# A change to a kernel

A Trainium2 kernel in raw Bass. Each change is traced through the code before it is run; then its result is given, and at the end why.

## The inputs

From the reference program:

~~~python
kernel_name = 'mk_decoder_postln_d2_seqx_r4_f9eee0'
~~~

The reference program's inputs, by name, type and shape:

~~~text
x: float32 [8, 256, 256]
ctx_1024: float32 [8, 256, 256]
_lenS2: int32 [8]
mask_Bx1x1xS2_if1: int32 [8, 1, 1, 256]
L0_attn_proj_q: float32 [8, 256, 128]
L0_attn_proj_k: float32 [256, 128]
L0_attn_proj_v: float32 [256, 128]
L0_attn_proj_o: float32 [8, 256, 128]
L0_xattn_W: float32 [256, 256]
L0_xattn_b: float32 [256]
L0_ffn_ln1_w: float32 [256]
L0_ffn_ln2_w: float32 [256]
L0_ffn_wq: float32 [256, 256]
L0_ffn_wk: float32 [256, 256]
L0_ffn_wv: float32 [256, 256]
L0_ffn_wo: float32 [256, 256]
L0_ffn_gate_w: float32 [8, 256]
L0_ffn_w1: float32 [8, 512, 256]
L0_ffn_w2: float32 [8, 256, 512]
L0_ffn_w3: float32 [8, 512, 256]
L1_attn_a: float32 [256]
L1_attn_b: float32 [256]
L1_attn_w_out: float32 [256, 256]
L1_attn_b_out: float32 [256]
L1_xattn_Wv: float32 [256, 256]
L1_xattn_bv: float32 [256]
L1_xattn_Wk: float32 [256, 256]
L1_xattn_bk: float32 [256]
L1_xattn_Wq: float32 [256, 256]
L1_xattn_bq: float32 [256]
L1_xattn_Wo: float32 [256, 256]
L1_xattn_bo: float32 [256]
L1_ffn_Wr: float32 [256, 8]
L1_ffn_br: float32 [8]
L1_ffn_W1: float32 [8, 256, 1024]
L1_ffn_b1: float32 [8, 1024]
L1_ffn_W2: float32 [8, 1024, 256]
L1_ffn_b2: float32 [8, 256]
~~~

## The kernel

This version passes the check below. Parts that the changes do not touch are left out, as marked.

~~~python
from contextlib import ExitStack
import concourse.bass as bass
from concourse import mybir
F32 = mybir.dt.float32
I32 = mybir.dt.int32
U32 = mybir.dt.uint32
ALU = mybir.AluOpType
ACT = mybir.ActivationFunctionType
AX = mybir.AxisListType
P = 128
B = 8
S = 256
D = 256
T2 = S // P
D2 = D // P
H0 = 8
HM = 16
HD = D // HM
E = 8
# ... lines 20 to 22 left out
FT1 = F1 // P
# ... lines 24 to 28 left out
NEG1 = -1e20
U_A = H0 + 1 + HM
U_C = HM
# ... lines 32 to 34 left out
def build(nc, A, out):
    with ExitStack() as ctx:
        def sb(name, shape, dt=F32):
            return ctx.enter_context(nc.sbuf_tensor("s_" + name, shape, dt))
        def sem(name):
            return ctx.enter_context(nc.semaphore(name))
# ... lines 41 to 43 left out
        bank = [ctx.enter_context(nc.psum_tensor(f"bank{i}", [P, 2, 256], F32)) for i in range(8)]
        sc_ps = bank[0:2]
        pt_ps = bank[2:4]
        W_BANK = (bank[4], bank[7])
        F_BANK = (bank[5], bank[6])
# ... lines 49 to 59 left out
        w3 = sb("w3", [P, E, D2, F0])
        w2 = sb("w2", [P, E, FT0, D])
        cw = wq0[:].rearrange("p a (c n) -> p (a c) n", n=D)
        wv1, wk1, wq1, wo1 = (cw[:, 2 * i:2 * i + 2, :] for i in range(4))
        wout = wx
        wr = sb("wr", [P, D2, E])
# ... lines 66 to 82 left out
        bout, bo1, bv1 = bx, ln2w, sb("bv1", [P, D])
        ah = sb("ah", [P, D2])
        av = sb("av", [P, D2])
        bvec = sb("bvec", [P, D2])
        bq1 = sb("bq1", [P, D2])
        bk1 = sb("bk1", [P, D2])
        bke = sb("bke", [P, D2])
        bko = sb("bko", [P, D2])
        br1 = sb("br1", [1, E])
# ... lines 92 to 95 left out
        cT = act_tile("cT")
# ... lines 97 to 100 left out
        probs = [act_tile(f"probs{i}") for i in range(3)]
# ... lines 102 to 105 left out
        xb = act_tile("xb")
# ... lines 107 to 110 left out
        QTm = act_tile("QTm")
        KTe = act_tile("KTe")
        KTo = act_tile("KTo")
        VmP = sb("VmP", [P, T2, D + HD])
        Vm = VmP[:, :, 0:D]
        On = act_tile("On")
        h = act_tile("h")
        n2 = act_tile("n2")
        nmax = sb("nmax", [P, 4, T2])
        rs0 = sb("rs0", [P, 3, T2])
        rr0 = sb("rr0", [P, 3, T2])
        rsm = sb("rsm", [P, T2, HM])
        rrm = sb("rrm", [P, T2, HM])
# ... lines 124 to 130 stand in the diff
        hF = wo0[:].rearrange("p h n -> p (h n)").rearrange("p (f n) -> p f n", n=S)
        mask_i = sb("mask_i", [P, S], I32)
        mask1 = sb("mask1", [P, S])
        class Norm:
# ... lines 135 to 141 left out
        nA, nC, nF = Norm("na"), Norm("nc"), Norm("nf")
# ... lines 143 to 188 left out
        msum = sb("msum", [P, D2])
        lr = sb("lr", [1, E])
        lmx = sb("lmx", [1, 8])
        lmi = sb("lmi", [1, 8], U32)
        x3, x3T, yT, x4, x4T, x5, x5T = x1, tT, nT, x2, xT, h, n2
        qF, kFe, kFo, vF = QTm, KTe, KTo, Vm
        rF, xF = wqm, wkm
# ... lines 196 to 200 left out
        consts = sem("consts")
# ... lines 202 to 204 left out
        cT_in = sem("cT_in")
        w_filled = [sem("w_filled0"), sem("w_filled1")]
        w_copied = [sem("w_copied0"), sem("w_copied1")]
        f_filled = [sem("f_filled0"), sem("f_filled1")]
        f_copied = [sem("f_copied0"), sem("f_copied1")]
        scores = sem("scores")
        smax = sem("smax")
# ... lines 212 to 214 left out
        turned = sem("turned")
# ... lines 216 to 246 left out
        y_out = [sem("y_out0"), sem("y_out1")]
        gi = sem("gi")
        yk_in = sem("yk_in")
# ... lines 250 to 261 stand in the diff
        pick_ok = sem("pick_ok")
        ex_in = sem("ex_in")
        f_r = sem("f_r")
        f_out = sem("f_out")
        out_done = sem("out_done")
        def need(eng, s, n):
            if isinstance(n, int) and n <= 0:
                return
            eng.wait_ge(s, n)
        def apart(eng):
            eng.nop(nofuse=True)
        class Work:
            def __init__(self, banks, filled, copied, per, base):
                self.banks, self.filled, self.copied, self.per, self.base = banks, filled, copied, per, base
            def ps(self, i):
                return self.banks[i % 2]
            def n(self, b, i):
                return b * self.per[i % 2] + (self.base[i % 2] + i // 2)
            def free(self, eng, b, i):
                need(eng, self.copied[i % 2], self.n(b, i))
            def full(self, eng, b, i):
                need(eng, self.filled[i % 2], self.n(b, i) + 1)
            def out(self, eng, b, i):
                need(eng, self.copied[i % 2], self.n(b, i) + 1)
            def fill(self, ins, i):
                ins.then_inc(self.filled[i % 2], 1)
            def copy(self, ins, i):
                ins.then_inc(self.copied[i % 2], 1)
        (CTXW, ATTN0, X1T, XATT, N1T, QM, KM, VM) = range(8, 16)
        HEADS0 = 16
        WA = Work(W_BANK, w_filled, w_copied, (12, 12), (0, 0))
        (OMT, PROJ, N2T, LOGIT, RANK) = range(5, 10)
        F_FIRST = Work(F_BANK, f_filled, f_copied, (5, 5), (0, 0))
        F_NEXT = Work(F_BANK, f_filled, f_copied, (5, 5), (-2, -3))
# ... lines 296 to 306 stand in the diff
        def _(sp):
            for t, name in ((wq0, "wq0"), (wk0, "wk0"), (wv0, "wv0")):
                sp.dma_start(t[:], A[name]).then_inc(w0_in, 16)
            sp.dma_start(xT[:], A["xT"][0]).then_inc(xT_in, 16)
            sp.dma_start(cT[:], A["cT"][0]).then_inc(cT_in, 16)
            sp.dma_start(x[:], A["x"][0]).then_inc(x_in, 16)
            sp.dma_start(lens_i[:], A["lens"].partition_broadcast(P)).then_inc(const_in, 16)
            sp.dma_start(bx[:], A["bx"].partition_broadcast(P)).then_inc(const_in, 16)
            sp.dma_start(ln2w[:], A["ln2w"].partition_broadcast(P)).then_inc(const_in, 16)
            sp.dma_start(bv1[:], A["bv1"].partition_broadcast(P)).then_inc(const_in, 16)
            for t, name in ((ln1w, "ln1w"), (av, "a"), (bvec, "b"), (bq1, "bq1"), (bk1, "bk1"), (br1, "br1"),
                            (wr, "wr")):
                sp.dma_start(t[:], A[name]).then_inc(const_in, 16)
            for t, name in ((wo0, "wo0"), (wx, "wx"), (wqm, "wqm"), (wkm, "wkm"), (wvm, "wvm"), (wom, "wom"),
                            (wg, "wg")):
                sp.dma_start(t[:], A[name]).then_inc(wA_in, 16)
            def residual_out(b):
                sp.wait_ge(hx_ok, b + 1)
                sp.dma_start(hx_d[bass.ds(b, 1)].rearrange("e p n -> p (e n)"),
                             xb[:].rearrange("p a b -> p (a b)")).then_inc(hx_out, 16)
            def loads(b, first, last):
                if not last:
                    FA(b).full(sp, b, 4)
                    sp.dma_start(xT[:], A["xT"][bass.ds(b + 1, 1)].rearrange("e p a n -> p (e a) n")).then_inc(xT_in, 16)
# ... lines 331 to 351 left out
            sp.dma_start(bo1[:], A["bo1"].partition_broadcast(P)).then_inc(wC_in, 16)
# ... lines 353 to 355 left out
            def slot_load(t, p, first):
# ... lines 357 to 361 left out
                sp.dma_start(xg[p], rows_d[bass.ds(row, P)]).then_inc(xg_in[p], 16)
            def slot_store(t, p):
                s = 2 * t + p
                sp.wait_ge(b_ys, s + 1)
                sp.dma_start(y_d[bass.ds(s * P, P)], yo[p]).then_inc(y_out[p], 16)
            for p in range(2):
                slot_load(0, p, True)
            with sp.Fori(0, SLOTS // 2 - 1) as t:
                for p in range(2):
                    slot_load(t + 1, p, False)
                    slot_store(t, p)
            for p in range(2):
                slot_store(SLOTS // 2 - 1, p)
# ... lines 375 to 394 stand in the diff
                sp.dma_start(W1s, A["W1"][bass.ds(e, 1)].rearrange("e p a n -> p (e a) n")).then_inc(ex_in, 16)
                sp.dma_start(W2s, A["W2"][bass.ds(e, 1)].rearrange("e p a n -> p (e a) n")).then_inc(ex_in, 16)
                sp.dma_start(b1s[:], A["b1"][bass.ds(e, 1)].rearrange("e p n -> p (e n)")).then_inc(ex_in, 16)
                sp.dma_start(b2s[:], A["b2"][bass.ds(e, 1)].rearrange("b n -> (b n)").partition_broadcast(P)).then_inc(ex_in, 16)
# ... lines 399 to 413 stand in the diff
        def _(g):
            g.memset(ident[:], 0.0).then_inc(cv, 1)
            g.memset(upper[:], 1.0).then_inc(cv, 1)
            g.memset(ones[:], 1.0).then_inc(consts, 1)
            g.memset(half[:], -0.5).then_inc(consts, 1)
            g.memset(run[:], 0.0).then_inc(consts, 1)
            g.wait_ge(cv, 2)
            g.affine_select(out=ident[:], in_=ident[:], compare_op=ALU.not_equal, fill=1.0, base=0,
                            pattern=[[-1, P]], channel_multiplier=1).then_inc(consts, 1)
            g.affine_select(out=upper[:], in_=upper[:], compare_op=ALU.is_gt, fill=0.0, base=0,
                            pattern=[[1, P]], channel_multiplier=-1).then_inc(consts, 1)
            big = dict(allow_small_or_imprecise_dtypes=True)
            g.iota(ki[:], [[1, S]], base=0, channel_multiplier=0, **big).then_inc(consts, 1)
            g.iota(qi[:], [[P, T2]], base=0, channel_multiplier=1, **big).then_inc(consts, 1)
            g.iota(ei[:], [[1, E]], base=0, channel_multiplier=0, **big).then_inc(consts, 1)
            g.iota(ebase[:], [[REG, E]], base=0, channel_multiplier=0, **big).then_inc(consts, 1)
            g.iota(thr[:], [[P, TOK // P]], base=0, channel_multiplier=0, **big).then_inc(consts, 1)
            g.iota(si[:], [[1, SLOTS]], base=0, channel_multiplier=0, **big).then_inc(consts, 1)
            g.iota(pidx[:], [[1, 1]], base=0, channel_multiplier=1, **big).then_inc(consts, 1)
# ... lines 433 to 435 left out
            def root(n, k):
                g.wait_ge(n.var, k)
                g.tensor_tensor(n.rstd[:], n.ve[:], half[:], ALU.pow).then_inc(n.root, 1)
            pc = sb("pc", [P, 1])
            qn = sb("qn", [P, T2])
            def end(b):
# ... lines 442 to 483 left out
            def gather(b):
                need(g, comb, b)
                need(g, yk_in, 64 * b)
                g.tensor_copy(gidx[:], yu_all[:, bass.ds(b, 1), :].rearrange("p b n -> p (b n)")).then_inc(gi, 1)
                g.wait_ge(gi, b + 1)
                apart(g)
                for t in range(T2):
                    for k in range(2):
# ... lines 492 to 513 stand in the diff
                need(g, f_out, b)
                for t in range(T2):
                    ins = g.tensor_tensor(rF[:, t, :], x5[:, t, :], b2s[:], ALU.add)
                ins.then_inc(f_r, 1)
                root(nF, b + 1)
            for p in range(2):
                g.wait_ge(y_out[p], 16 * (SLOTS // 2))
# ... lines 521 to 531 stand in the diff
                a.wait_ge(smax, nm)
                for t in range(T2):
                    ins = a.activation(dst[:, t, :], src[:, t, :], ACT.Exp, bias=bias[:, t:t + 1], scale=scale,
                                       accum_out=acc(t))
                ins.then_inc(expd, 1)
            def copy_f(b, i):
                FA(b).full(a, b, i)
                ps = FA(b).ps(i)
                if i > 0:
                    ins = a.activation(QT[:, 2 * i - 2:2 * i, :], ps[:], ACT.Copy)
                else:
# ... lines 543 to 554 stand in the diff
            def copy_w(W, b, i, dst):
                W.full(a, b, i)
                W.copy(a.activation(dst, W.ps(i)[:], ACT.Copy), i)
            for i in range(5):
                copy_f(0, i)
            def end(b, i):
# ... lines 561 to 567 left out
            def layer0(b, first, last):
                for i in range(H0 + 3):
                    if i < H0:
                        u = U_A * b + i
                        if i >= 3:
                            a.wait_ge(turned, u - 2)
# ... lines 574 to 592 left out
                for t in range(D2):
                    ins = a.activation(nT[:, t, :], WA.ps(N1T)[:, t, :], ACT.Copy, scale=ln1w[:, t:t + 1])
                WA.copy(ins, N1T)
                WA.full(a, b, QM)
                WA.copy(a.activation(QTm[:], WA.ps(QM)[:], ACT.Copy, scale=1.0 / SQM), QM)
# ... lines 598 to 610 stand in the diff
            layer0(0, True, False)
            with a.Fori(1, B - 1) as b:
                layer0(b, False, False)
# ... lines 614 to 617 left out
            a.activation(ah[:], av[:], ACT.Tanh).then_inc(consts, 1)
            def slot(s, p, first):
# ... lines 620 to 622 left out
                a.activation(xgT[p], bank[p][:, 0, :].rearrange("p (t n) -> p t n", t=2), ACT.Copy).then_inc(b_xs, 1)
# ... lines 624 to 627 left out
            def slot_out(s, p, first):
# ... lines 629 to 631 left out
                a.activation(hidT[p], bank[6][:].rearrange("p a (c n) -> p (a c) n", n=P), ACT.Copy).then_inc(b_ts, 1)
# ... lines 633 to 640 left out
            slots(1)
            with a.Fori(2, SLOTS // 2) as t:
# ... lines 643 to 689 stand in the diff
                return pe.matmul(o, l, rh, start=(k == 0), stop=(k == n - 1))
            def proj(b, i):
                FA(b).free(pe, b, i)
# ... lines 693 to 705 left out
            def turn(W, b, i, src):
                W.free(pe, b, i)
                for t in range(T2):
                    for d in range(D2):
                        ins = pe.transpose(W.ps(i)[:, d, t * P:(t + 1) * P], src[:, t, d * P:(d + 1) * P], ident[:])
                W.fill(ins, i)
            def lin(W, b, i, lT, rh, n=D):
                W.free(pe, b, i)
                for t in range(T2):
                    for d in range(D2):
                        ins = mm(W.ps(i)[:, t, 0:n], lT[:, d, t * P:(t + 1) * P], rh[:, d, :], d, D2)
                W.fill(ins, i)
            def linT(W, b, i, w, xt):
                W.free(pe, b, i)
                for o in range(D2):
                    for d in range(D2):
                        ins = mm(W.ps(i)[:, o, :], w[:, d, o * P:(o + 1) * P], xt[:, d, :], d, D2)
                W.fill(ins, i)
            def turn_probs(src, k, u, ringed):
                if ringed:
                    pe.wait_ge(turned_sb, u - 1)
                for t in range(T2):
# ... lines 728 to 734 stand in the diff
                            pe.wait_ge(expd if W is WA else smax, u_of(i) - 1)
                        j, p0 = i // 8, 32 * ((i % 8) // 2)
                        kk = (ke, ko)[i % 2]
                        for t in range(T2):
                            ins = mm(sc_ps[i % 2][:, t, :], q[p0:p0 + 32, j, t * P:(t + 1) * P], kk[p0:p0 + 32, j, :], 0, 1)
                        ins.then_inc(scores, 1)
                    if 2 <= i < HM + 2:
                        k = i - 2
                        pe.wait_ge(expd, u_of(k) + 1)
# ... lines 744 to 749 stand in the diff
                            for j in range(4):
                                k = 4 * g + j
                                ins = mm(W.ps(i0 + 2 * g)[32 * j:32 * j + 32, 0, :],
                                         VmP[:, m, k * HD:k * HD + 32], ring[k % len(ring)][:, m, :], m, T2)
                        W.fill(ins, i0 + 2 * g)
# ... lines 755 to 762 left out
            pe.wait_ge(consts, 12)
# ... lines 764 to 768 left out
            def end(b, i):
# ... lines 770 to 792 left out
            def layer0(b, first, last):
# ... lines 794 to 841 left out
                pe.wait_ge(expd, u(H0) + 1)
                turn_probs(probs[2], 0, 0, False)
                pe.wait_ge(turned_sb, u(H0) + 1)
# ... lines 845 to 848 left out
                linT(WA, b, QM, wqm, nT)
                linT(WA, b, KM, wkm, nT)
                lin(WA, b, VM, nT, wvm)
                WA.out(pe, b, KM)
                WA.out(pe, b, VM)
# ... lines 854 to 860 stand in the diff
            layer0(B - 1, False, True)
            for i in (0, 2, 6, 8):
                end(B, i)
# ... lines 864 to 912 left out
                slot_up(2 * t + 1, 1, False)
                slot_down(2 * t, 0, False)
# ... lines 915 to 975 stand in the diff
            v.wait_ge(consts, 12)
            idv = ident[:].rearrange("p (g two n) -> p g two n", two=2, n=HD)
            v.tensor_reduce(even[:], idv[:, :, 0, :], AX.XY, ALU.add).then_inc(consts, 1)
            v.tensor_reduce(odd[:], idv[:, :, 1, :], AX.XY, ALU.add).then_inc(consts, 1)
            v.wait_ge(consts, 14)
            v.wait_ge(const_in, 16 * 11)
            v.tensor_scalar(bke[:], bk1[:], even[:, 0:1], None, ALU.mult)
            v.tensor_scalar(bko[:], bk1[:], odd[:, 0:1], None, ALU.mult).then_inc(consts, 1)
            def finish_norm(n, k, src, dst, done, mean=True):
                v.wait_ge(n.root, k + 1)
                for t in range(T2):
                    if mean:
                        ins = v.tensor_scalar(dst[:, t, :], src[:, t, :], n.mv[:, t, 0:1], n.rstd[:, t:t + 1],
                                              ALU.subtract, ALU.mult)
                    else:
                        ins = v.tensor_scalar(dst[:, t, :], src[:, t, :], n.rstd[:, t:t + 1], None, ALU.mult)
                ins.then_inc(done, 1)
            def stats(n, k, ks, src):
                for t in range(T2):
                    ins = v.bn_stats(n.st[:, t, :], src[:, t, :])
                ins.then_inc(n.stats, 1)
                v.wait_ge(n.stats, k + 1)
                apart(v)
                for t in range(T2):
                    ins = v.bn_aggr(n.mv[:, t, :], n.st[:, t, :])
                ins.then_inc(n.mean, 1)
                v.wait_ge(n.mean, ks + 1)
                v.tensor_scalar(n.ve[:], n.mv[:, :, 1], EPS, None, ALU.add).then_inc(n.var, 1)
# ... lines 1004 to 1029 left out
            def head_out(W, b, i0, g, n, ue):
                v.wait_ge(expd, ue)
                hs = slice(4 * g, 4 * g + 4)
                v.reciprocal(rrm[:, :, hs], rsm[:, :, hs]).then_inc(inv_m, 1)
                v.wait_ge(inv_m, 4 * n + (g + 1))
                i = i0 + 2 * g + 1
                W.full(v, b, i)
                for t in range(T2):
                    ins = v.tensor_tensor(On[:, t, 64 * g:64 * g + 64].rearrange("p (h n) -> p h n", n=HD),
                                          W.ps(i)[:, t, 0:P].rearrange("p (h n) -> p h n", n=32)[:, :, 0:HD],
                                          rrm[:, t, hs].unsqueeze(2).broadcast_to([P, 4, HD]), ALU.mult)
                W.copy(ins, i)
# ... lines 1042 to 1213 left out
            v.tensor_reduce(yf[:], ymul[:].rearrange("p t k e -> p (t k) e"), AX.X, ALU.add).then_inc(route_pos, 1)
            v.wait_ge(route_pos, 3 * B + 3)
            link(v.tensor_copy(yu_all[:].rearrange("p b n -> p (b n)"), yf[:]))
            def slot(s, p, first):
# ... lines 1218 to 1220 left out
                v.tensor_tensor(hid[p], bank[3 + 2 * p][:].rearrange("p a b -> p (a b)"), gate[p], ALU.mult).then_inc(b_hid, 1)
# ... lines 1222 to 1233 left out
                slot(2 * t + 1, 1, False)
                slot_y(t, 0, False)
            slots(1)
# ... lines 1237 to 1255 stand in the diff
                v.wait_ge(comb1, 2 * b + 1)
                for t in range(T2):
                    ins = v.scalar_tensor_tensor(r[:, t, :], yk[0][:, t, :], pk[:, t, 0:1], x[:, t, :], ALU.mult, ALU.add)
                ins.then_inc(comb1, 1)
                v.wait_ge(comb1, 2 * b + 2)
                for t in range(T2):
# ... lines 1262 to 1314 stand in the diff
        return np.asarray(w).reshape(2, P, -1).transpose(1, 0, 2)
    def a(name):
        return np.asarray(inputs[name])
    def turned(x):
        return x.reshape(B, S, 2, P).transpose(0, 3, 2, 1)
# ... lines 1320 to 1344 left out
        "wout": tiled(a("L1_attn_w_out").T),
        "bout": a("L1_attn_b_out"),
        "wv1": tiled(a("L1_xattn_Wv")),
        "wk1": tiled(a("L1_xattn_Wk")),
        "wq1": tiled(a("L1_xattn_Wq")),
        "wo1": tiled(a("L1_xattn_Wo")),
# ... lines 1351 to 1354 left out
        "wr": tiled(a("L1_ffn_Wr")),
# ... lines 1356 to 1362 left out
def kernel(**inputs):
# ... lines 1364 to 1366 left out
    arrays, A = {}, {}
    for name, v in lay(inputs).items():
        arrays[f"in_{name}"] = v
        A[name] = nc.dram_tensor(f"in_{name}", v.shape, mybir.dt.from_np(v.dtype), kind="ExternalInput").ap()
# ... lines 1371 to 1374 left out
~~~

## The check

Each version is built for the chip and then run in the instruction-level simulator with its race detector on. The run must end, and the outputs must be finite and agree with the reference within bounds. A version can fail by a data race, a semaphore race, a deadlock, NaN or inf, wrong values, a read of memory that it has not written, or a refusal by the build. The simulator fills memory that was never written with NaN and refuses most reads of bytes that still belong to an earlier tile. The race detector takes semaphore waits and drains, with what follows from them, as order. Queue order serves between TensorE's matmuls and transposes, except in the row-tile case below; on another engine it does not order a compute instruction's write after an earlier compute instruction's read, whatever the distance. It also counts as data races, when nothing orders them, two engines on one PSUM bank and 32-partition quadrant, reads included; two matmuls from different row tiles of one tiling mode into one bank and quadrant; and two Pool instructions in which different Q7 cores both read or both write the same 16 partitions, the cores being counted from each operand's start partition. A wait on an engine's compute instruction covers its earlier compute instructions. Most reads of SBUF or PSUM bytes last written under another tensor's name are refused, padding included.

## Change 1, to the kernel above

~~~diff
--- before.py
+++ after.py
@@ -124,7 +124,10 @@
         W1s = QT[:].rearrange("p h n -> p (h n)").rearrange("p (t f) -> p t f", t=D2)
         ring0 = [probsT[i][:] for i in range(2)] + [OT[:, 2 * i:2 * i + 2, :] for i in range(4)]
         ring1 = [w1[:, i, :, 0:S] for i in range(6)]
-        OTq = r
+        OTq0, OTq1 = r, w3[:, 0, :, 0:S]
+        oT = w3[:, 1, :, 0:S]
+        r5 = w3[:, 2, :, 0:S]
+        x4b = w3[:, 3, :, 0:S]
         W2s = OT[:].rearrange("p h n -> p (h n)").rearrange("p (f d) -> p f d", d=D)
         b1s = sb("b1s", [P, FT1])
         b2s = sb("b2s", [P, D])
@@ -250,12 +253,12 @@
         hx_in = sem("hx_in")
         comb1 = sem("comb1")
         comb = sem("comb")
-        c_r = sem("c_r")
         x3_ok = sem("x3_ok")
         scan_ok = sem("scan_ok")
         x4_ok = sem("x4_ok")
         x5_ok = sem("x5_ok")
-        cb = sem("cb")
+        x3b_ok = sem("x3b_ok")
+        x4b_ok = sem("x4b_ok")
         mi_in = sem("mi_in")
         mask1_ok = sem("mask1_ok")
         rt1 = sem("rt1")
@@ -296,11 +299,19 @@
         F_LAST = Work(F_BANK, f_filled, f_copied, (5, 5), (-5, -5))
         def FA(b):
             return F_NEXT if not isinstance(b, int) or 0 < b < B else F_FIRST if b == 0 else F_LAST
-        (K1, V1, X3T, SSM, X4T, Q1) = range(6)
-        HEADS1 = 6
-        (O1T, PROJ1, X5T, ROUTE) = range(14, 18)
-        WC = Work(W_BANK, w_filled, w_copied, (9, 9), (12 * B, 12 * B))
-        FC = Work(F_BANK, f_filled, f_copied, (3, 2), (5 * B, 5 * B))
+        (O1T, PROJ1, X3T, SSM, X5T, ROUTE, X4T, UP, K1, Q1, DOWN, V1) = (0, 1, 2, 3, 4, 5, 6, 7, 11, 12, 13, 14)
+        HEADS1 = 0
+        WC = Work(W_BANK, w_filled, w_copied, (4, 4), (12 * B, 12 * B))
+        BEGIN = (X3T, SSM, X4T, K1, Q1, V1)
+        END = (O1T, PROJ1, X5T, ROUTE, UP, UP + 1, UP + 2, UP + 3, DOWN)
+        class Bodies(Work):
+            def n(self, b, i):
+                if not isinstance(b, int):
+                    return b * self.per[i % 2] + (self.n(1, i) - self.per[i % 2])
+                done = [(c, j) for c in range(-1, B + 1) for j in range(15)
+                        if (j in BEGIN and c + 1 < B) or (j in END and c - 1 >= 0)]
+                return self.base[i % 2] + sum(1 for u in done if u < (b, i) and u[1] % 2 == i % 2)
+        FC = Bodies(F_BANK, f_filled, f_copied, (8, 7), (5 * B, 5 * B))
         U0 = U_A * B
         block = ctx.enter_context(nc.Block())
         @block.sync
@@ -375,20 +386,17 @@
             for p in range(2):
                 sp.wait_ge(y_out[p], 16 * (SLOTS // 2))
             sp.wait_ge(hx_out, 16 * B)
-            def loads_c(b, first):
-                if not first:
-                    sp.wait_ge(comb, b)
-                    WC.full(sp, b - 1, V1)
+            def x_load(b):
                 sp.dma_start(x[:], hx_d[bass.ds(b, 1)].rearrange("e p n -> p (e n)")).then_inc(hx_in, 16)
+            def mask_load(b):
+                sp.dma_start(mask_i[:], A["mask"][bass.ds(b, 1)].rearrange("b n -> (b n)").partition_broadcast(P)).then_inc(mi_in, 16)
+            def cT_load(b):
                 sp.dma_start(cT[:], A["cT"][bass.ds(b, 1)].rearrange("e p a n -> p (e a) n")).then_inc(cT_in, 16)
-                if not first:
-                    sp.wait_ge(mask1_ok, b)
-                sp.dma_start(mask_i[:], A["mask"][bass.ds(b, 1)].rearrange("b n -> (b n)").partition_broadcast(P)).then_inc(mi_in, 16)
             def expert_load(b):
                 sp.wait_ge(pick_ok, b + 1)
                 if not isinstance(b, int) or b > 0:
-                    FC.full(sp, b - 1, 4)
-                    FC.out(sp, b - 1, 3)
+                    FC.full(sp, b, DOWN)
+                    FC.out(sp, b, UP + 3)
                     sp.wait_ge(f_r, b)
                 apart(sp)
                 e = sp.value_load(lmi[0:1, 0:1], min_val=0, max_val=E - 1)
@@ -399,15 +407,29 @@
             def store_c(b):
                 sp.wait_ge(f_out, b + 1)
                 sp.dma_start(out[bass.ds(b, 1)].rearrange("e (a p) n -> p (e a) n", p=P), xF[:]).then_inc(out_done, 16)
-            loads_c(0, True)
-            loads_c(1, False)
-            expert_load(0)
-            with sp.Fori(1, B - 1) as b:
-                loads_c(b + 1, False)
-                store_c(b - 1)
-                expert_load(b)
-            store_c(B - 2)
-            expert_load(B - 1)
+            def body(b, load, expert, store):
+                if load:
+                    sp.wait_ge(comb, b + 2)
+                    x_load(b + 2)
+                if store:
+                    store_c(b - 2)
+                if expert:
+                    expert_load(b - 1)
+                if load:
+                    sp.wait_ge(mask1_ok, b + 2)
+                    mask_load(b + 2)
+                    FC.full(sp, b, V1)
+                    cT_load(b + 2)
+            x_load(0)
+            cT_load(0)
+            mask_load(0)
+            body(-1, True, False, False)
+            body(0, True, False, False)
+            body(1, True, True, False)
+            with sp.Fori(2, B - 2) as b:
+                body(b, True, True, True)
+            for b in range(B - 2, B + 1):
+                body(b, False, True, True)
             store_c(B - 1)
             sp.wait_ge(out_done, 16 * B)
         @block.gpsimd
@@ -492,22 +514,26 @@
                         j = 2 * t + k
                         g.indirect_dma_start(yk[k][:, t, :], None, y_d,
                                              bass.IndirectOffsetOnAxis(ap=gidx[:, j:j + 1], axis=0)).then_inc(yk_in, 16)
-            def layer1(b, first, last):
-                root(nC, 3 * b + 1)
-                if not last:
-                    gather(b + 1)
-                g.wait_ge(x3_ok, b + 1)
-                for t in range(T2):
-                    ins = g.tensor_tensor(xb[:, t, :], x3[:, t, :], bout[:], ALU.add)
-                ins.then_inc(cb, 1)
-                root(nC, 3 * b + 2)
-                g.wait_ge(x4_ok, b + 1)
-                for t in range(T2):
-                    ins = g.tensor_tensor(xb[:, t, :], x4[:, t, :], bo1[:], ALU.add)
-                ins.then_inc(cb, 1)
-                if not first:
+            def body(b, begin, end, more):
+                if begin:
+                    root(nC, 2 * (b + 1) + 1)
+                    if more:
+                        gather(b + 2)
+                    g.wait_ge(x3_ok, b + 2)
+                    for t in range(T2):
+                        ins = g.tensor_tensor(xb[:, t, :], x3[:, t, :], bout[:], ALU.add)
+                    ins.then_inc(x3b_ok, 1)
+                if end:
+                    root(nA, b + 4 * B)
+                if not isinstance(b, int) or 0 <= b < B:
+                    g.wait_ge(x4_ok, b + 1)
+                    for t in range(T2):
+                        ins = g.tensor_tensor(x4b[:, t, :], x4[:, t, :], bo1[:], ALU.add)
+                    ins.then_inc(x4b_ok, 1)
+                if begin:
+                    root(nC, 2 * (b + 1) + 2)
+                if end:
                     ffn_part(b - 1)
-                root(nC, 3 * b + 3)
             def ffn_part(b):
                 g.wait_ge(ex_in, 64 * (b + 1))
                 g.wait_ge(x5_ok, b + 1)
@@ -521,11 +547,14 @@
             g.wait_ge(plan, 17)
             g.wait_ge(wC_in, 16 * 7)
             gather(0)
-            layer1(0, True, False)
-            with g.Fori(1, B - 1) as b:
-                layer1(b, False, False)
-            layer1(B - 1, False, True)
-            ffn_part(B - 1)
+            body(-1, True, False, True)
+            body(0, True, False, True)
+            body(1, True, True, True)
+            with g.Fori(2, B - 2) as b:
+                body(b, True, True, True)
+            body(B - 2, True, True, False)
+            body(B - 1, False, True, False)
+            body(B, False, True, False)
         @block.scalar
         def _(a):
             def exps(src, dst, bias, scale, acc, nm):
@@ -543,12 +572,12 @@
                     a.activation(KT[:], ps[:, 0, :], ACT.Copy)
                     ins = a.activation(V[:], ps[:, 1, :].rearrange("p (t n) -> p t n", t=2), ACT.Copy)
                 FA(b).copy(ins, i)
-            def four_heads(W, b, i0, k):
-                for g in range(HM // 4):
-                    if k == min(4 * g + 6, HM - 1):
-                        if g >= 2:
-                            W.full(a, b, i0 + 2 * g - 3)
-                        copy_half(W, b, i0 + 2 * g, OTq[:, g % 2, :])
+            def four_heads(W, b, i0, i, OTq):
+                if i >= 6 and i % 4 == 2:
+                    g = (i - 6) // 4
+                    if g >= 2:
+                        W.full(a, b, i0 + 2 * g - 3)
+                    copy_half(W, b, i0 + 2 * g, OTq[:, g % 2, :])
             def copy_half(W, b, i, dst):
                 W.full(a, b, i)
                 W.copy(a.activation(dst, W.ps(i)[:, 0, :], ACT.Copy), i)
@@ -598,13 +627,14 @@
                 WA.full(a, b, KM)
                 a.activation(KTe[:], WA.ps(KM)[:], ACT.Copy, scale=even[:, 0:1])
                 WA.copy(a.activation(KTo[:], WA.ps(KM)[:], ACT.Copy, scale=odd[:, 0:1]), KM)
-                for k in range(HM):
-                    u = U_A * b + H0 + 1 + k
-                    if k >= 3:
-                        a.wait_ge(turned, u - 2)
-                    exps(sc_ps[k % 2], probs[k % 3], nmax[:, k % 4], 1.0,
-                         lambda t: rsm[:, t, k:k + 1], u + 1)
-                    four_heads(WA, b, HEADS0, k)
+                for k in range(HM + 3):
+                    if k < HM:
+                        u = U_A * b + H0 + 1 + k
+                        if k >= 3:
+                            a.wait_ge(turned, u - 2)
+                        exps(sc_ps[k % 2], probs[k % 3], nmax[:, k % 4], 1.0,
+                             lambda t: rsm[:, t, k:k + 1], u + 1)
+                    four_heads(WA, b, HEADS0, k, OTq0)
                     if not last and k < 2:
                         copy_f(b + 1, 3 + k)
             a.wait_ge(consts, 14)
@@ -643,47 +673,62 @@
                 slots(t)
             slot_out(SLOTS - 1, 1, False)
             def ffn_up(b, i):
-                FC.full(a, b, i)
+                FC.full(a, b, UP + i)
                 if i == 0:
-                    a.wait_ge(ex_in, 64 * (b + 1))
+                    a.wait_ge(ex_in, 64 * b)
                 for j in range(2):
                     f = 2 * i + j
-                    ins = a.activation(hF[:, f, :], FC.ps(i)[:, j, :], ACT.Relu, bias=b1s[:, f:f + 1])
-                FC.copy(ins, i)
-            def layer1(b, first):
-                WC.full(a, b, K1)
+                    ins = a.activation(hF[:, f, :], FC.ps(UP + i)[:, j, :], ACT.Relu, bias=b1s[:, f:f + 1])
+                FC.copy(ins, UP + i)
+            def keys(b):
+                FC.full(a, b, K1)
                 for t in range(D2):
-                    a.activation(kFe[:, t, :], WC.ps(K1)[:, t, :], ACT.Identity, bias=bke[:, t:t + 1],
+                    a.activation(kFe[:, t, :], FC.ps(K1)[:, t, :], ACT.Identity, bias=bke[:, t:t + 1],
                                  scale=even[:, 0:1])
-                    ins = a.activation(kFo[:, t, :], WC.ps(K1)[:, t, :], ACT.Identity, bias=bko[:, t:t + 1],
+                    ins = a.activation(kFo[:, t, :], FC.ps(K1)[:, t, :], ACT.Identity, bias=bko[:, t:t + 1],
                                        scale=odd[:, 0:1])
-                WC.copy(ins, K1)
-                WC.full(a, b, X3T)
-                for t in range(D2):
-                    ins = a.activation(x3T[:, t, :], WC.ps(X3T)[:, t, :], ACT.Copy, scale=bvec[:, t:t + 1])
-                WC.copy(ins, X3T)
-                copy_w(WC, b, X4T, x4T[:])
-                WC.full(a, b, Q1)
-                for t in range(D2):
-                    ins = a.activation(qF[:, t, :], WC.ps(Q1)[:, t, :], ACT.Identity, bias=bq1[:, t:t + 1])
-                WC.copy(ins, Q1)
-                for k in range(HM):
-                    u = U_C * b + (U0 + k)
-                    exps(probs[k % 3], probs[k % 3], nmax[:, k % 4], -1.0, lambda t: rsm[:, t, k:k + 1], u + 1)
-                    four_heads(WC, b, HEADS1, k)
-                    if not first and k < 4:
-                        ffn_up(b - 1, k)
-                copy_w(WC, b, O1T, x3T[:])
-                WC.full(a, b, X5T)
-                for t in range(D2):
-                    ins = a.activation(x5T[:, t, :], WC.ps(X5T)[:, t, :], ACT.Copy, accum_out=msum[:, t:t + 1])
-                WC.copy(ins, X5T)
+                FC.copy(ins, K1)
+            def between(b, i, begin, end):
+                if end:
+                    if i == 0:
+                        copy_w(FC, b, O1T, oT)
+                    if i == 6:
+                        FC.full(a, b, X5T)
+                        for t in range(D2):
+                            ins = a.activation(x5T[:, t, :], FC.ps(X5T)[:, t, :], ACT.Copy, accum_out=msum[:, t:t + 1])
+                        FC.copy(ins, X5T)
+                    if 12 <= i < 16:
+                        ffn_up(b, i - 12)
+                if begin:
+                    if i == 3:
+                        FC.full(a, b, X3T)
+                        for t in range(D2):
+                            ins = a.activation(x3T[:, t, :], FC.ps(X3T)[:, t, :], ACT.Copy, scale=bvec[:, t:t + 1])
+                        FC.copy(ins, X3T)
+                    if i == 9:
+                        copy_w(FC, b, X4T, x4T[:])
+                    if i == 16:
+                        keys(b)
+                    if i == 17:
+                        FC.full(a, b, Q1)
+                        for t in range(D2):
+                            ins = a.activation(qF[:, t, :], FC.ps(Q1)[:, t, :], ACT.Identity, bias=bq1[:, t:t + 1])
+                        FC.copy(ins, Q1)
+            def body(b, begin, heads, end):
+                for i in range(HM + 3):
+                    if heads and i < HM:
+                        u = U_C * b + (U0 + i)
+                        exps(probs[i % 3], probs[i % 3], nmax[:, i % 4], -1.0, lambda t: rsm[:, t, i:i + 1], u + 1)
+                    if heads:
+                        four_heads(WC, b, HEADS1, i, OTq1)
+                    between(b, i, begin, end)
             a.wait_ge(consts, 16)
-            layer1(0, True)
-            with a.Fori(1, B) as b:
-                layer1(b, False)
-            for i in range(4):
-                ffn_up(B - 1, i)
+            body(-1, True, False, False)
+            body(0, True, True, False)
+            with a.Fori(1, B - 1) as b:
+                body(b, True, True, True)
+            body(B - 1, False, True, True)
+            body(B, False, False, True)
         @block.tensor
         def _(pe):
             def mm(o, l, rh, k, n):
@@ -728,7 +773,7 @@
                     for m in range(T2):
                         ins = pe.transpose(pt_ps[k % 2][:, m, t * P:(t + 1) * P], src[:, t, m * P:(m + 1) * P], ident[:])
                 ins.then_inc(turned, 1)
-            def heads(W, b, u_of, q, ke, ko, ring, i0, between):
+            def heads(W, b, u_of, q, ke, ko, ring, OTq, i0, between, values=None):
                 for i in range(HM + 5):
                     if i < HM:
                         if i >= 2:
@@ -744,6 +789,8 @@
                         turn_probs(probs[k % 3], k, u_of(k), k >= 2)
                     if i >= 6 and i % 4 == 2:
                         g = (i - 6) // 4
+                        if g == 0 and values:
+                            values()
                         pe.wait_ge(turned_sb, u_of(4 * g + 3) + 1)
                         W.free(pe, b, i0 + 2 * g)
                         for m in range(T2):
@@ -854,7 +901,7 @@
                 def between(i):
                     if not last and i < 2:
                         proj(b + 1, 3 + i)
-                heads(WA, b, lambda k: U_A * b + (H0 + 1 + k), QTm, KTe, KTo, ring0, HEADS0, between)
+                heads(WA, b, lambda k: U_A * b + (H0 + 1 + k), QTm, KTe, KTo, ring0, OTq0, HEADS0, between)
             layer0(0, True, False)
             with pe.Fori(1, B - 1) as b:
                 layer0(b, False, False)
@@ -915,61 +962,77 @@
             slot_t(SLOTS - 1, 1, False)
             slot_down(SLOTS - 1, 1, False)
             def ffn_up(b, i):
-                FC.free(pe, b, i)
+                FC.free(pe, b, UP + i)
                 for j in range(2):
                     f = 2 * i + j
                     for d in range(D2):
-                        ins = mm(FC.ps(i)[:, j, :], W1s[:, d, f * P:(f + 1) * P], x5T[:, d, :], d, D2)
-                FC.fill(ins, i)
+                        ins = mm(FC.ps(UP + i)[:, j, :], W1s[:, d, f * P:(f + 1) * P], x5T[:, d, :], d, D2)
+                FC.fill(ins, UP + i)
             def ffn_down(b):
-                FC.out(pe, b, 2)
-                FC.out(pe, b, 3)
+                FC.out(pe, b, UP + 2)
+                FC.out(pe, b, UP + 3)
+                FC.free(pe, b, DOWN)
                 for t in range(T2):
                     for f in range(FT1):
-                        ins = mm(FC.ps(4)[:, t, :], hF[:, f, t * P:(t + 1) * P], W2s[:, f, :], f, FT1)
-                FC.fill(ins, 4)
-            def layer1(b, first):
-                pe.wait_ge(cT_in, 16 * B + 16 * (b + 1))
-                linT(WC, b, K1, wk1, cT)
-                lin(WC, b, V1, cT, wv1)
-                pe.wait_ge(x3_ok, b + 1)
-                turn(WC, b, X3T, x3)
-                pe.wait_ge(scan_ok, b + 1)
-                lin(WC, b, SSM, yT, wout)
-                pe.wait_ge(x4_ok, b + 1)
-                turn(WC, b, X4T, x4)
-                WC.out(pe, b, X4T)
-                linT(WC, b, Q1, wq1, x4T)
-                WC.out(pe, b, Q1)
+                        ins = mm(FC.ps(DOWN)[:, t, :], hF[:, f, t * P:(t + 1) * P], W2s[:, f, :], f, FT1)
+                FC.fill(ins, DOWN)
+            def body(b, begin, with_heads, end):
                 def between(i):
-                    if first:
-                        return
-                    if i < 4:
+                    if end:
                         if i == 0:
+                            WC.out(pe, b - 1, HEADS1 + 7)
+                            turn(FC, b, O1T, On)
+                        if i == 2:
+                            FC.out(pe, b, O1T)
+                            lin(FC, b, PROJ1, oT, wo1)
+                        if i == 6:
+                            pe.wait_ge(x5_ok, b)
+                            turn(FC, b, X5T, x5)
+                        if i == 8:
+                            FC.out(pe, b, X5T)
+                            FC.free(pe, b, ROUTE)
+                            for d in range(D2):
+                                ins = mm(FC.ps(ROUTE)[0:1, 0, 0:E], msum[:, d:d + 1], wr[:, d, :], d, D2)
+                            FC.fill(ins, ROUTE)
+                        if i == 12:
                             pe.wait_ge(ex_in, 64 * b)
-                        ffn_up(b - 1, i)
-                    if i == HM:
-                        ffn_down(b - 1)
-                heads(WC, b, lambda k: U_C * b + (U0 + k), qF, kFe, kFo, ring1, HEADS1, between)
-                WC.out(pe, b, O1T - 1)
-                turn(WC, b, O1T, On)
-                WC.out(pe, b, O1T)
-                lin(WC, b, PROJ1, x3T, wo1)
-                pe.wait_ge(x5_ok, b + 1)
-                turn(WC, b, X5T, x5)
-                WC.out(pe, b, X5T)
-                WC.free(pe, b, ROUTE)
-                for d in range(D2):
-                    ins = mm(WC.ps(ROUTE)[0:1, 0, 0:E], msum[:, d:d + 1], wr[:, d, :], d, D2)
-                WC.fill(ins, ROUTE)
+                        if 12 <= i < 16:
+                            ffn_up(b, i - 12)
+                    if begin:
+                        if i == 3:
+                            pe.wait_ge(x3_ok, b + 2)
+                            turn(FC, b, X3T, x3)
+                        if i == 5:
+                            pe.wait_ge(scan_ok, b + 2)
+                            lin(FC, b, SSM, yT, wout)
+                        if i == 9:
+                            pe.wait_ge(x4_ok, b + 2)
+                            turn(FC, b, X4T, x4)
+                        if i == 16:
+                            pe.wait_ge(cT_in, 16 * B + 16 * (b + 2))
+                            linT(FC, b, K1, wk1, cT)
+                        if i == 17:
+                            FC.out(pe, b, X4T)
+                            linT(FC, b, Q1, wq1, x4T)
+                    if end and i == 19:
+                        ffn_down(b)
+                    if begin and i == 20:
+                        lin(FC, b, V1, cT, wv1)
+                if with_heads:
+                    FC.out(pe, b - 1, K1)
+                    FC.out(pe, b - 1, Q1)
+                    heads(WC, b, lambda k: U_C * b + (U0 + k), qF, kFe, kFo, ring1, OTq1, HEADS1, between,
+                          lambda: FC.out(pe, b - 1, V1))
+                else:
+                    for i in range(HM + 5):
+                        between(i)
             pe.wait_ge(wC_in, 16 * 7)
-            layer1(0, True)
-            with pe.Fori(1, B) as b:
-                layer1(b, False)
-            pe.wait_ge(ex_in, 64 * B)
-            for i in range(4):
-                ffn_up(B - 1, i)
-            ffn_down(B - 1)
+            body(-1, True, False, False)
+            body(0, True, True, False)
+            with pe.Fori(1, B - 1) as b:
+                body(b, True, True, True)
+            body(B - 1, False, True, True)
+            body(B, False, False, True)
         @block.vector
         def _(v):
             v.memset(VmP[:, :, D:D + HD], 0.0)
@@ -1237,19 +1300,7 @@
             with v.Fori(2, SLOTS // 2) as t:
                 slots(t)
             slot_y(SLOTS // 2 - 1, 1, False)
-            def ffn_end(b):
-                FC.full(v, b, 4)
-                v.wait_ge(f_r, b + 1)
-                FC.copy(v.tensor_tensor(rF[:], FC.ps(4)[:], rF[:], ALU.add), 4)
-                FC.out(v, b, 4)
-                stats(nF, b, b, rF)
-                need(v, out_done, 16 * b)
-                finish_norm(nF, b, rF, xF, f_out)
-            def layer1(b, first):
-                v.wait_ge(mi_in, 16 * (b + 1))
-                v.tensor_scalar(mask1[:], mask_i[:], 0.0, NEG1, ALU.is_equal, ALU.mult).then_inc(mask1_ok, 1)
-                WC.full(v, b, V1)
-                WC.copy(v.tensor_tensor(vF, WC.ps(V1)[:], bv1[:].unsqueeze(1).broadcast_to([P, 2, D]), ALU.add), V1)
+            def combine(b):
                 v.wait_ge(yk_in, 64 * (b + 1))
                 v.wait_ge(hx_in, 16 * (b + 1))
                 v.tensor_copy(pk[:].rearrange("p t k -> p (t k)"), pk_all[:, bass.ds(b, 1), :].rearrange("p b n -> p (b n)")).then_inc(comb1, 1)
@@ -1262,53 +1313,94 @@
                     ins = v.scalar_tensor_tensor(r[:, t, :], yk[1][:, t, :], pk[:, t, 1:2], r[:, t, :], ALU.mult, ALU.add)
                 ins.then_inc(comb, 1)
                 v.wait_ge(comb, b + 1)
-                stats(nC, 3 * b, 3 * b, r)
-                finish_norm(nC, 3 * b, r, x3, x3_ok)
-                v.wait_ge(consts, 16)
-                WC.out(v, b, X3T)
-                for t in range(D2):
-                    ins = v.tensor_tensor_scan(yT[:, t, :], ah[:, t:t + 1].broadcast_to([P, S]), x3T[:, t, :], 0.0,
-                                               ALU.mult, ALU.add)
-                ins.then_inc(scan_ok, 1)
-                WC.full(v, b, SSM)
-                v.wait_ge(cb, 2 * b + 1)
-                WC.copy(v.tensor_tensor(r[:], WC.ps(SSM)[:], xb[:], ALU.add), SSM)
-                WC.out(v, b, SSM)
-                stats(nC, 3 * b + 1, 3 * b + 1, r)
-                finish_norm(nC, 3 * b + 1, r, x4, x4_ok)
+                stats(nC, 2 * b, 2 * b, r)
+            def finish_expert(b):
+                need(v, out_done, 16 * b)
+                finish_norm(nF, b, rF, xF, f_out)
+            def mask_of(b):
+                v.wait_ge(mi_in, 16 * (b + 1))
+                v.tensor_scalar(mask1[:], mask_i[:], 0.0, NEG1, ALU.is_equal, ALU.mult).then_inc(mask1_ok, 1)
+            def between(b, i, begin, end, out_before):
+                if i == 0:
+                    if begin:
+                        combine(b + 1)
+                    if out_before:
+                        finish_expert(b - 2)
+                if i == 1 and begin:
+                    finish_norm(nC, 2 * (b + 1), r, x3, x3_ok)
+                if i == 3 and end:
+                    v.wait_ge(x4b_ok, b)
+                    FC.full(v, b, PROJ1)
+                    FC.copy(v.tensor_tensor(r5, FC.ps(PROJ1)[:], x4b, ALU.add), PROJ1)
+                    FC.out(v, b, PROJ1)
+                    stats(nA, b + (4 * B - 1), b + (2 * B - 1), r5)
+                if i == 4 and end:
+                    need(v, f_r, b - 1)
+                    finish_norm(nA, b + (4 * B - 1), r5, x5, x5_ok)
+                if i == 4 and begin:
+                    FC.out(v, b, X3T)
+                    for t in range(D2):
+                        ins = v.tensor_tensor_scan(yT[:, t, :], ah[:, t:t + 1].broadcast_to([P, S]), x3T[:, t, :], 0.0,
+                                                   ALU.mult, ALU.add)
+                    ins.then_inc(scan_ok, 1)
+                if i == 6 and begin:
+                    FC.full(v, b, SSM)
+                    v.wait_ge(x3b_ok, b + 2)
+                    FC.copy(v.tensor_tensor(r[:], FC.ps(SSM)[:], xb[:], ALU.add), SSM)
+                    FC.out(v, b, SSM)
+                    stats(nC, 2 * (b + 1) + 1, 2 * (b + 1) + 1, r)
+                if i == 7 and begin:
+                    need(v, x4b_ok, b + 1)
+                    finish_norm(nC, 2 * (b + 1) + 1, r, x4, x4_ok)
+                if i == 9 and end:
+                    FC.full(v, b, ROUTE)
+                    FC.copy(v.scalar_tensor_tensor(lr[:], FC.ps(ROUTE)[0:1, 0, 0:E], 1.0 / S, br1[:], ALU.mult, ALU.add), ROUTE)
+                    FC.out(v, b, ROUTE)
+                    apart(v)
+                    v.max(lmx[:], lr[:]).then_inc(rt1, 1)
+                    v.wait_ge(rt1, b)
+                    apart(v)
+                    v.max_index(lmi[:], lmx[:], lr[:]).then_inc(pick_ok, 1)
+                if i == 16 and begin:
+                    mask_of(b + 1)
+            def last_steps(b, begin, end):
+                if end:
+                    FC.full(v, b, DOWN)
+                    v.wait_ge(f_r, b)
+                    FC.copy(v.tensor_tensor(rF[:], FC.ps(DOWN)[:], rF[:], ALU.add), DOWN)
+                if begin:
+                    FC.full(v, b, V1)
+                    FC.copy(v.tensor_tensor(vF, FC.ps(V1)[:], bv1[:].unsqueeze(1).broadcast_to([P, 2, D]), ALU.add), V1)
+                if end:
+                    FC.out(v, b, DOWN)
+                    stats(nF, b - 1, b - 1, rF)
+            def body(b, begin, heads, end, out_before):
                 for i in range(HM + 2):
-                    if i < HM:
+                    if heads and i < HM:
                         uu = U_C * b + (U0 + i)
                         if i >= 3:
                             v.wait_ge(turned, uu - 2)
                         masked_max(uu, i, lambda t: mask1[:], 1.0 / SQM, sc_ps[i % 2], probs[i % 3])
-                    if i >= 2:
+                    if heads and i >= 2:
                         k = i - 2
                         copy_ring(WC, b, HEADS1, U_C * b + (U0 + k), k, ring1)
-                    if i >= 9 and i % 4 == 1:
+                    if heads and i >= 9 and i % 4 == 1:
                         g = (i - 9) // 4
                         head_out(WC, b, HEADS1, g, b + B, U_C * b + (U0 + 4 * g + 4))
-                head_out(WC, b, HEADS1, HM // 4 - 1, b + B, U_C * b + (U0 + HM))
-                if not first:
-                    ffn_end(b - 1)
-                v.wait_ge(cb, 2 * b + 2)
-                WC.full(v, b, PROJ1)
-                WC.copy(v.tensor_tensor(r[:], WC.ps(PROJ1)[:], xb[:], ALU.add), PROJ1)
-                WC.out(v, b, PROJ1)
-                stats(nC, 3 * b + 2, 3 * b + 2, r)
-                finish_norm(nC, 3 * b + 2, r, x5, x5_ok)
-                WC.full(v, b, ROUTE)
-                WC.copy(v.scalar_tensor_tensor(lr[:], WC.ps(ROUTE)[0:1, 0, 0:E], 1.0 / S, br1[:], ALU.mult, ALU.add), ROUTE)
-                WC.out(v, b, ROUTE)
-                apart(v)
-                v.max(lmx[:], lr[:]).then_inc(rt1, 1)
-                v.wait_ge(rt1, b + 1)
-                apart(v)
-                v.max_index(lmi[:], lmx[:], lr[:]).then_inc(pick_ok, 1)
-            layer1(0, True)
-            with v.Fori(1, B) as b:
-                layer1(b, False)
-            ffn_end(B - 1)
+                    between(b, i, begin, end, out_before)
+                if heads:
+                    head_out(WC, b, HEADS1, HM // 4 - 1, b + B, U_C * b + (U0 + HM))
+                last_steps(b, begin, end)
+            v.wait_ge(consts, 16)
+            body(-1, True, False, False, False)
+            body(0, True, True, False, False)
+            body(1, True, True, True, False)
+            body(2, True, True, True, True)
+            with v.Fori(3, B - 1) as b:
+                body(b, True, True, True, True)
+            body(B - 1, False, True, True, True)
+            body(B, False, False, True, True)
+            finish_expert(B - 1)
 def lay(inputs):
     import numpy as np
     def tiled(w):
~~~

### Trace

1. Hunks in order.
- Buffers: `OTq` splits into `OTq0 = r` and `OTq1 = w3[:, 0]`. New views `oT`, `r5`, `x4b` are `w3[:, 1..3, :, 0:S]`.
- Semaphores: `c_r` and `cb` go; `x3b_ok` and `x4b_ok` come.
- Layer 1 work is renumbered. WC (banks 4, 7) holds only heads 0..7. FC (banks 5, 6) is a `Bodies` with 15 indices and per (8, 7).
- sync: loads and stores move into `body`.
- gpsimd: roots of nC at 2 per batch, root of nA at `b + 4 * B`.
- scalar: `four_heads` is called per i up to HM+2; keys, Q1 and the expert work move into `between`.
- tensor: the same interleave, with `values`.
- vector: `combine`, `mask_of`, `between`, `last_steps`.

2. Are the new views legal? `w3` is [P, 8, 2, F0], and a 512-wide bank feeds `hid`, so 0:S fits. All are views of one tensor, so no name changes. `OTq1`, `oT`, `r5` and `x4b` are written by scalar, scalar, vector and gpsimd before their reads. Their first writes follow TensorE fills that come after the slot matmuls. No SBUF is added.

3. FC order. TensorE issues 0 (i=0), 1 (2), 2 (3), 3 (5), 4 (6), 5 (8), 6 (9), 7..10 (12..15), 11 (16), 12 (17), 13 (19), 14 (20). This is index order, as `n` assumes. Evens: 0,2,4,6,8,10,12,14 = 8; odds = 7. Body -1 has 4 even and 2 odd, and body 0 the same. So body 1 starts at base+8 and base+4, and the symbolic form is exact from b=1.

4. Does any symbolic call reach body 0? Yes: `FC.out(pe, b - 1, K1)` at b=1. Symbolic: n(1,11) = 4+5 = 9, minus 7 = 2, so the wait is base+3. True: n(0,11) = 2+1 = 3, needing base+4. That wait is one too low.

5. Does the low wait hurt? The next line is `FC.out(pe, b - 1, Q1)`: symbolic 14-8 = 6, true 4+2 = 6, so it is exact. Scalar runs `keys(b)` at i=16 and Q1 at i=17, and a wait on an engine's compute instruction covers its earlier compute instructions. K1's copies are therefore covered. V1: 15-8 = 7, true 7. Increments on each `f_copied` are serialised by `free`, so no semaphore race arises.

6. WC: per (4,4), and `WC.out(pe, b-1, HEADS1 + 7)` is linear: 12B + 4(b-1) + 4. Body B uses 7*4+3+1 = 32. Exact.

7. Loads. x: `comb >= b+2`, then `x_load(b+2)`; `combine(b+1)` waits for 16(b+2). cT: `cT_load(b+2)` follows V1's fill, the last reader; TensorE waits 16B+16(b+2) for batch b+1, and the loads then number B+b+2. Loads run for b=-1..5 and reach batch 7. `expert_load(b-1)` waits for DOWN and UP+3 of body b-1, symbolic from 1 and exact; `ex_in` 64b matches.

8. Deadlock, middle trip. TensorE i=3 needs x3 from vector i=1, which needs gpsimd's root, which needs combine's stats at i=0. Vector i=3 needs PROJ1 (TensorE i=2) and oT (scalar i=0). Vector i=4 needs gpsimd's nA root, which comes after `gather(b+2)` and x3b, all available. Vector i=7 needs `x4b_ok` b+1, which gpsimd gives before its second nC root. TensorE i=12 needs `pick_ok` from vector i=9 and scores only up to 9. Body 8 needs `store_c(6)`, met by `finish_expert(6)` at its i=0. No cycle appears.

9. Overwrites across engines.
- x4b: rewritten after `root(nA, b + 4 * B)`, which follows the PROJ1 add that reads it.
- x4: `need(v, x4b_ok, b + 1)`.
- x5: `need(v, f_r, b - 1)`; its TensorE read precedes the later PROJ1 fill.
- xb: the next x3_ok follows the SSM add.
- rF: `f_out`, then `f_r`.
- kFe and qF: K1 and Q1 are filled after score 15.
- vF: V1 at i=20 follows the last heads at i=18.
- probs[0]: the copy of head 15 waited for its turn.

10. Is nA's base right? `b + 4B - 1` and `2B - 1` depend on layer-0 norms in left-out lines, so this stays open. The differing stats and mean counts look chosen to match them.

11. Does `mask_of` at i=16 overwrite `mask1` while `masked_max` 15 reads it on vector? Queue order does not cover that. The body of `masked_max` is left out. It produces probs and then a maximum of them; if those are separate vector operations, the second needs a wait on the first, and that wait covers the mask read. If it is one fused operation, this pair is exposed.

12. Is mask1's write seen by its first reader? For b≥0, `head_out` at i=17 waits for `inv_m` from a later vector instruction, which covers the write. From body -1 to body 0 only the V1 add and the scores wait intervene; neither follows from mask1's write. The old code had the stats waits here. The Trainium skill's VectorE page reports that one intervening DVE operation removes the stale read, and the V1 add is such an operation. Whether the detector accepts that is not settled by printed lines.

13. PSUM: every FC fill, DOWN and ROUTE included, goes through `free`. Banks 5 and 6 left the slot phase before x3 exists. Score row tiles stay in banks 0 and 1. In layer 0, head group 3 is now copied at i=18 instead of 15, after the same TensorE fill.

14. Values: five residual and norm steps per batch are kept. x3+bout feeds SSM, x4+bo1 feeds PROJ1, and mask (b+1) is made after batch b's last score. The arithmetic is unchanged.

15. Weighing: the one wrong count (K1 at b=1) is closed by `FC.out(pe, b - 1, Q1)`. The riskiest new access is vector's rewrite and first read of `mask1`, which rests on an unseen wait inside `masked_max` and on the intervening V1 add. If the version fails, a data race there is likeliest; the printed lines otherwise favour a pass.

Verdict before the run: it passes the check (chance of passing: 62 in 100).

### Result

The version failed with a data race.

~~~text
RaceCondition: Single-core race (core 0)
READ(s_mask1) without proper synchronization with prior op WRITE(s_mask1) which is DVE instruction #1316, but this READ is only synchronized with DVE instructions through #1315.
Prior Instruction I-5763 : DVE TensorScalarPtr wait:S[mi_in]>=16 out=[dt.float32@s_mask1_set:[[256, 128], [1, 256]]] in=[dt.int32@s_mask_i_set:[[256, 128], [1, 256]], 0, -100000000000000000000] op0=AluOpType.is_equal reverse0=False op1=AluOpType.mult reverse1=False apply_transpose=False is_tensor_scalar_addr=False is_scalar_tensor_tensor=False is_tensor_tensor_scan=False negate_second_output=False  update:S[mask1_ok]++1
Current Instruction I-5768 : DVE TENSOR_TENSOR_REDUCE_ADD_MIN out=[dt.float32@s_probs0_set:[[512, 128], [1, 256]], dt.float32@s_nmax_set:[[8, 128], [1, 1]]] in=[dt.float32@bank0_set:[[512, 128], [1, 256]], dt.float32@s_mask1_set:[[256, 128], [1, 256]], 300000000000000000000000000000000000000, -0.25] isa_opcode=174 verify=True op_name=TENSOR_TENSOR_REDUCE_ADD_MIN rd1_en=True subdim=0 shape=CustomDveShape.TTSS imm2=0.0 row=1 perf_max=0 stateful=False 
~~~

## Trying a fix

Step 12 found it: write #1316 is `mask_of(0)` in body -1, and body 0's first masked maximum is ordered only through #1315. It needs `mask1_ok`. The message's fused TENSOR_TENSOR_REDUCE_ADD_MIN also settles step 11: head 15's read needs `smax` before `mask_of(b + 1)`.

~~~diff
--- before.py
+++ after.py
@@ -1363,4 +1363,5 @@
                     v.max_index(lmi[:], lmx[:], lr[:]).then_inc(pick_ok, 1)
                 if i == 16 and begin:
+                    v.wait_ge(smax, U_C * b + (U0 + HM))
                     mask_of(b + 1)
             def last_steps(b, begin, end):
@@ -1376,4 +1377,6 @@
                     stats(nF, b - 1, b - 1, rF)
             def body(b, begin, heads, end, out_before):
+                if heads:
+                    v.wait_ge(mask1_ok, b + 1)
                 for i in range(HM + 2):
                     if heads and i < HM:
~~~

Body b reads mask b, whose write gives `mask1_ok` its count b + 1. Head 15's maximum brings `smax` to U_C * b + U0 + HM, the count `exps` already waits for; at b = -1 this is U0, reached in layer 0. Both increments are issued before their waits, so no deadlock arises. The remaining risk is a fault hidden behind the first one, most likely in nA's counts, which rest on left-out lines. Chance of passing: 80 in 100.

The patched version passed the check.

The run confirms that the reported race is gone and no other fault showed; the patched version was not run on a chip. The patch cures the fault and keeps the interleave. The `smax` hunk was not tested alone, and that its pair was exposed rests on left-out lines of `masked_max` and `copy_ring`. `FC.out(pe, b - 1, K1)` stays one low at b=1, covered by Q1's wait.

## Why change 1 failed

The check's printed rule decides the case: waits and drains, with what follows from them, are order, and among compute instructions queue order serves only between TensorE's matmuls and transposes, except in the row-tile case. The V1 add between the write and the read is therefore no order. Before the change, the `comb1` and stats waits stood between `mask1` and the heads.

The same rule covers the rewrite of `mask1` at i=16: queue order does not put a Vector write after an earlier Vector read, whatever the distance.

On a chip the reported read is probably safe (not run). The Trainium skill's VectorE page warns that the DRAIN does not make same-engine read-after-write safe, but in its measured cases one intervening DVE operation removes the stale read, and the V1 add intervenes.

The trace in hindsight. Step 12 reached the place: "From body -1 to body 0 only the V1 add and the scores wait intervene; neither follows from mask1's write." It then left open whether the detector accepts an intervening operation, though the check's text settles that. The chip measurement on the VectorE page was mixed with the checker's rule. Step 15 compounded this by resting the access on an "unseen wait inside `masked_max`" and forecasting a pass.

Step 11 raised a second pair, the rewrite of `mask1` after head 15's read. Its two-operation reading, which would have closed the pair, is false for the instruction reported. The pair was likely exposed too, though no run reported it, and the patched version has an `smax` wait against it. The counts in steps 3 to 6 hold on recount. Step 14's "five residual and norm steps per batch" is one too many for the changed phase: the printed layer 1 code has four, ending in `x3`, `x4`, `x5` and `xF`, both before and after the change. The miscount does not touch the race.

To carry over. When a reordering moves a Vector write away from the waits that used to follow it, check the first peeled body as well as the steady loop for a wait that depends on that write before its Vector reader, and for one that depends on the previous Vector reader before the write. An intervening operation does not satisfy this checker, even where the VectorE page reports it enough on the chip.
